# A change to a kernel

A Trainium2 kernel in Tile for eight cores. Each change is traced through the code before it is run; then its result is given, and at the end why.

## The inputs

From the reference program:

~~~python
kernel_name = 'mk_vit_tower_cls_d1_tok_img1024_r4_1e375f'
~~~

The reference program's inputs, by name, type and shape, before any split over the cores:

~~~text
x: bfloat16 [8, 512, 256, 4]
cls_tok: bfloat16 [1, 1, 256]
L0_tok_weight: bfloat16 [256, 4]
L0_tok_weighted_sum: bfloat16 [256, 256]
L0_attn_w_qkv: bfloat16 [768, 256]
L0_attn_b_qkv: bfloat16 [768]
L0_attn_w_out: bfloat16 [256, 256]
L0_attn_b_out: bfloat16 [256]
L0_ffn_W_router: bfloat16 [256, 8]
L0_ffn_W_gate: bfloat16 [8, 256, 512]
L0_ffn_b_gate: bfloat16 [8, 512]
L0_ffn_W_up: bfloat16 [8, 256, 512]
L0_ffn_b_up: bfloat16 [8, 512]
L0_ffn_W_out: bfloat16 [8, 512, 256]
L0_ffn_b_out: bfloat16 [8, 256]
~~~

## The kernel

This version passes the check below. Parts that the changes do not touch are left out, as marked.

~~~python
import numpy as np
import ml_dtypes
# ... lines 3 to 8 stand in the diff
ACT = mybir.ActivationFunctionType
OP = mybir.AluOpType
AX = mybir.AxisListType
NTOK = 513
NP = 528
NQ = 544
NG = 65
TT = 88
E = 8
HALVES = [(0, 257), (257, 271)]
NEWTON = 2
PIECES = [(0, 2), (2, 2), (4, 2)]
def input_shard_spec():
    return {"x": (("core_a", "core_b", "hbm"), None, None, None)}
def _consts():
    q = np.arange(128)
    ident = np.eye(128)
# ... lines 26 to 38 stand in the diff
        tc.tile_pool(name="ps", bufs=4, space=bass.MemoryType.PSUM) as ps,
    ):
        def pst(name, tag="m"):
            return ps.tile([128, 512], F32, name=name, tag=tag, bufs=4 if tag == "m" else 2)
        def psb(name, tag="m"):
            return ps.tile([128, 1024], BF, name=name, tag=tag, bufs=4 if tag == "m" else 2)
# ... lines 45 to 52 stand in the diff
                cc.wait_inc(sem, inc, acquire=[dst[:]])
        for i, (t0, nt) in enumerate(PIECES):
            for t in range(nt):
# ... lines 56 to 62 stand in the diff
        xin = ins["x"].rearrange("a (t p) i d -> p (a t) (i d)", p=128)
        cst = sb.tile([128, cnp.shape[1]], BF, name="cst")
        ws = sb.tile([128, 2, 256], BF, name="ws")
        wd = sb.tile([128, 2, 4], BF, name="wd")
        nc.sync.dma_start(out=wd[:], in_=ins["L0_tok_weight"].rearrange("(k p) d -> p k d", p=128))
        nc.scalar.dma_start(out=cst[:], in_=cdram[:, :])
        nc.sync.dma_start(out=ws[:], in_=ins["L0_tok_weighted_sum"].rearrange("(k p) i -> p k i", p=128))
        for t in range(2):
            pool.dma_start(out=xs[:, t, :], in_=xin[:, t, :])
        for t in range(2, 4):
            nc.sync.dma_start(out=xs[:, t, :], in_=xin[:, t, :])
        ident = cst[:, 0:128]
# ... lines 75 to 80 stand in the diff
        nc.sync.dma_start(out=wqkv[:], in_=ins["L0_attn_w_qkv"].rearrange("(k p) c -> p k c", p=128))
        wor = sb.tile([128, 2, 256], BF, name="wor")
        nc.sync.dma_start(out=wor[:], in_=ins["L0_attn_w_out"].rearrange("(k p) c -> p k c", p=128))
        bqkv = ins["L0_attn_b_qkv"]
        bq = sb.tile([8, 32], BF, name="bq")
        nc.sync.dma_start(out=bq[:], in_=bqkv[0:256].rearrange("(h c) -> h c", c=32))
# ... lines 87 to 89 left out
        nc.sync.dma_start(out=bo[:], in_=ins["L0_attn_b_out"].rearrange("(a c) -> a c", a=1))
        wr = sb.tile([128, 2, 8], BF, name="wr")
        nc.sync.dma_start(out=wr[:], in_=ins["L0_ffn_W_router"].rearrange("(k p) e -> p k e", p=128))
        bgu = sb.tile([64, 128], BF, name="bgu")
        nc.sync.dma_start(out=bgu[0:32, :], in_=ins["L0_ffn_b_gate"].rearrange("e (m p) -> (e m) p", p=128))
        nc.sync.dma_start(out=bgu[32:64, :], in_=ins["L0_ffn_b_up"].rearrange("e (m p) -> (e m) p", p=128))
        bout = sb.tile([8, 256], BF, name="bout")
        nc.sync.dma_start(out=bout[:], in_=ins["L0_ffn_b_out"][:, :])
# ... lines 98 to 103 stand in the diff
        warm = sb.tile([128, 512], BF, name="warm")
        dve.memset(warm[:], 0.0)
        wps = pst("warmps", "acc")
        for _ in range(8):
# ... lines 108 to 113 stand in the diff
        dve.memset(xT[:, :, 0:1], 0.0)
        dve.memset(xT[:, :, NTOK:NP], 0.0)
        hn = sb.tile([128, 2, NQ], BF, name="hn")
        dve.memset(hn[:, :, NP:NQ], 0.0)
        wo = sb.tile([128, 2, 512], BF, name="wo")
# ... lines 119 to 126 left out
        for d in range(4):
            dve.tensor_scalar(out=dg[:, 0, d, :], in0=ident, scalar1=wdf[:, 0, d:d + 1], scalar2=None, op0=OP.mult)
            act.mul(dg[:, 1, d, :], ident, wdf[:, 1, d:d + 1])
        wemb = sb.tile([128, 2, 4, 256], BF, name="wemb")
        for oc in range(2):
            for ic in range(2):
                p = pst("wembp")
                pe.matmul(p[:, :], lhsT=ws[:, oc, ic * 128:(ic + 1) * 128], rhs=dg[:, oc].rearrange("p d o -> p (d o)"), start=True, stop=True)
                eng = act.copy if ic == 0 else dve.tensor_copy
                eng(out=wemb[:, ic, :, oc * 128:(oc + 1) * 128], in_=p[:, :].rearrange("p (d o) -> p d o", d=4))
        h32 = sb.tile([128, 2, NP], F32, name="h32")
        h16 = sb.tile([128, 2, NP], BF, name="h16")
        for t in range(4):
            p = psb("xtp")
            xv = xs[:, t, :].rearrange("p (i d) -> p i d", d=4)
            for ic in range(2):
                for d in range(4):
                    k = ic * 4 + d
                    pe.transpose(p[:, k * 128:(k + 1) * 128], xv[:, ic * 128:(ic + 1) * 128, d], ident)
            eng = act.copy if t % 2 == 1 else dve.tensor_copy
            eng(out=xT[:, :, 1 + t * 128:1 + (t + 1) * 128], in_=p[:, :].rearrange("p (k n) -> p k n", k=8))
        def embed(c0, cn, oc):
            p = pst("hp")
            for k in range(8):
                pe.matmul(p[:, 0:cn], lhsT=wemb[:, k // 4, k % 4, oc * 128:(oc + 1) * 128], rhs=xT[:, k, c0:c0 + cn],
                          start=(k == 0), stop=(k == 7 and c0 > 0), skip_group_check=True)
            if c0 == 0:
                pe.matmul(p[:, 0:1], lhsT=clsr[0:1, oc * 128:(oc + 1) * 128], rhs=onerow[:, 0:1], start=False, stop=True, skip_group_check=True)
            act.copy(out=h16[:, oc, c0:c0 + cn], in_=p[:, 0:cn])
            dve.tensor_copy(out=h32[:, oc, c0:c0 + cn], in_=p[:, 0:cn])
        def ln_var(sq, nt, tag):
            var = pst("var", tag)
            for t in range(nt):
                for oc in range(2):
                    pe.matmul(var[0:TT, t:t + 1], lhsT=sq[:, oc, t * TT:(t + 1) * TT], rhs=ones[:, 0:1], start=(oc == 0), stop=(oc == 1), skip_group_check=True)
            return var
        def ln_rstd(var, nt, rs, y32=None):
            x_ = wk.tile([TT, 6], F32, name="lnx")[:, 0:nt]
            y_ = (wk.tile([TT, 6], F32, name="lny") if y32 is None else y32)[:, 0:nt]
            a_ = wk.tile([TT, 6], F32, name="lna")[:, 0:nt]
            dve.tensor_scalar(out=x_, in0=var[0:TT, 0:nt], scalar1=1e-5, scalar2=None, op0=OP.add)
            yield
            dve.tensor_scalar(out=a_.bitcast(I32), in0=x_.bitcast(I32), scalar1=1, scalar2=None, op0=OP.arith_shift_right)
            yield
            dve.tensor_scalar(out=y_.bitcast(I32), in0=a_.bitcast(I32), scalar1=-1.0, scalar2=float(0x5F3759DF), op0=OP.mult, op1=OP.add)
            yield
            for it in range(NEWTON):
                dve.tensor_tensor(out=a_, in0=y_, in1=y_, op=OP.mult)
                yield
                dve.scalar_tensor_tensor(out=a_, in0=a_, scalar=-0.5, in1=x_, op0=OP.mult, op1=OP.mult)
                yield
                if it == NEWTON - 1:
                    dve.scalar_tensor_tensor(out=rs[:, 0, 0:nt], in0=a_, scalar=1.5, in1=y_, op0=OP.add, op1=OP.mult)
                dve.scalar_tensor_tensor(out=y_, in0=a_, scalar=1.5, in1=y_, op0=OP.add, op1=OP.mult)
                yield
            dve.tensor_tensor(out=rs[:, 1, 0:nt], in0=y_, in1=rs[:, 0, 0:nt], op=OP.subtract)
            yield
        def ln_bcast(rs, t0, nt, tag):
            rb = pst("rb", tag)
            for t in range(nt):
                for k in range(2):
                    pe.matmul(rb[:, t * TT:(t + 1) * TT], lhsT=rs[:, k, t0 + t:t0 + t + 1].to_broadcast([TT, 128]), rhs=ident[0:TT, 0:TT], start=(k == 0), stop=(k == 1), skip_group_check=True)
            return rb[:, 0:nt * TT].unsqueeze(1).to_broadcast([128, 2, nt * TT])
        hc1 = sb.tile([128, 2, NP], F32, name="hc1", tag="hc")
        sq1 = sb.tile([128, 2, NP], BF, name="sq1", tag="sq")
        def mean1(c0, cn):
            mean = pst("mean", "t")
            for oc in range(2):
                pe.matmul(mean[:, 0:cn], lhsT=ones[:], rhs=h16[:, oc, c0:c0 + cn], start=(oc == 0), stop=(oc == 1))
            return mean
        def center1(mean, c0, cn):
            dve.tensor_tensor(out=hc1[:, :, c0:c0 + cn], in0=h32[:, :, c0:c0 + cn], in1=mean[:, 0:cn].unsqueeze(1).to_broadcast([128, 2, cn]), op=OP.subtract)
# ... lines 199 to 203 left out
        ma = mean1(*HALVES[0])
        center1(ma, *HALVES[0])
        embed(*HALVES[1], 1)
        square1(*HALVES[0])
        mb = mean1(*HALVES[1])
# ... lines 209 to 215 stand in the diff
            n = len(grp)
            p = psb("wop", tag)
            for j, (sid, off) in enumerate(grp):
                for oc in range(2):
                    pe.transpose(p[:, j * 256 + oc * 128:j * 256 + (oc + 1) * 128], wo[:, oc, off:off + 128], ident)
            eng(out=wsh[:, a:a + n, :], in_=p[:, 0:n * 256].rearrange("p (s c) -> p s c", s=n))
# ... lines 222 to 225 left out
        for kc in range(2):
            p = psb("wtp", "t")
            for k in range(6):
                pe.transpose(p[:, k * 128:(k + 1) * 128], wqkv[:, k, kc * 128:(kc + 1) * 128], ident)
            wtp.append(p)
        windows(0, act.copy, "acc")
        var1 = ln_var(sq1, 6, "acc")
        for kc, p in enumerate(wtp):
            act.copy(out=wqT[:, kc, :], in_=p[:, 0:256])
            for dup in range(2):
                act.copy(out=wkT[:, kc, :, dup, :], in_=p[:, 256:512].rearrange("c (g d) -> c g d", d=16))
            act.copy(out=wvT[:, kc].rearrange("c d g -> c g d"), in_=p[:, 512:768].rearrange("c (g d) -> c g d", d=16))
        rs1 = wk.tile([TT, 2, 6], BF, name="lnrs")
        lnc = ln_rstd(var1, 6, rs1)
        next(lnc)
        blkf = sb.tile([128, 8], F32, name="blkf")
        dve.tensor_copy(out=blkf[:], in_=blk)
        lq = sb.tile([8, 4, 32], BF, name="lq")
        dve.tensor_copy(out=lq[:], in_=bq[:].unsqueeze(1).to_broadcast([8, 4, 32]))
        next(lnc)
        lk = sb.tile([16, 8, 16], BF, name="lk")
        dve.tensor_copy(out=lk[:], in_=bkv[:, 0, :].unsqueeze(1).to_broadcast([16, 8, 16]))
        lvt = sb.tile([16, 16], BF, name="lvt")
        p = psb("lvp", "acc")
        pe.transpose(p[0:16, 0:16], bkv[:, 1, :], ident[0:16, 0:16])
        dve.tensor_copy(out=lvt[:], in_=p[0:16, 0:16])
        next(lnc)
        par16 = sb.tile([16, 2], F32, name="par16")
        dve.tensor_reduce(out=par16[:], in_=d16[0:16, :].rearrange("p (a t) -> p t a", t=2), axis=AX.X, op=OP.add)
        next(lnc)
        lv = sb.tile([16, 4, 2, 16], BF, name="lv")
        for d2 in range(2):
            dve.tensor_scalar(out=lv[:, :, d2, :], in0=lvt[:].unsqueeze(1).to_broadcast([16, 4, 16]), scalar1=par16[:, d2:d2 + 1], scalar2=None, op0=OP.mult)
            next(lnc)
        pair = sb.tile([16, 8], BF, name="pair")
        dve.tensor_tensor(out=pair[:], in0=d16[0:16, 0:16:2], in1=d16[0:16, 1:16:2], op=OP.add)
        next(lnc)
        bT = sb.tile([128, 32], F32, name="bT")
        p = pst("btp", "acc")
        pe.matmul(p[:, 0:8], lhsT=lq[:].rearrange("k a b -> k (a b)"), rhs=ident[0:8, 0:8], start=True, stop=True, skip_group_check=True)
        pe.matmul(p[:, 8:24], lhsT=lk[:].rearrange("k a b -> k (a b)"), rhs=ident[0:16, 0:16], start=True, stop=True, skip_group_check=True)
        pe.matmul(p[:, 24:32], lhsT=lv[:].rearrange("k a b c -> k (a b c)"), rhs=pair[:], start=True, stop=True, skip_group_check=True)
        dve.tensor_copy(out=bT[:], in_=p[:, 0:32])
        windows(4, act.copy, "t")
        for _ in lnc:
# ... lines 271 to 273 left out
        for oc in range(2):
            pe.matmul(p[:, oc:oc + 1], lhsT=bo[0:1, oc * 128:(oc + 1) * 128], rhs=onerow[:, 0:1], start=True, stop=True, skip_group_check=True)
        dve.tensor_copy(out=boT[:], in_=p[:, 0:2])
        bguT = sb.tile([128, 64], F32, name="bguT")
        p = psb("bgp", "acc")
        pe.transpose(p[:, 0:64], bgu[:, :], ident[0:64, 0:64])
        act.copy(out=bguT[:], in_=p[:, 0:64])
        nident = sb.tile([128, 128], BF, name="nident")
        act.mul(nident[:], ident, -1.0)
        for (t0, nt) in ((0, 3), (3, 3)):
            c0, cn = t0 * TT, nt * TT
            rbb = ln_bcast(rs1, t0, nt, "m")
            dve.tensor_tensor(out=hn[:, :, c0:c0 + cn], in0=hc1[:, :, c0:c0 + cn], in1=rbb, op=OP.mult)
        windows(8, act.copy)
        for oc in range(2):
# ... lines 289 to 323 left out
        def scores(j, half):
            t0, t1 = blocks[j]
# ... lines 326 to 328 left out
            for t in (range(t0, t0 + 3) if half == 0 else range(t0 + 3, t1)):
                for b in range(4):
                    for sp in range(2):
                        g = (2 * t + sp) * 4 + b
                        c = ((t - t0) * 4 + b) * 16
                        pe.matmul(s_[64 * sp:64 * sp + 64, c:c + 16], lhsT=qxv[:, g, :], rhs=kd[:, g, :], start=(t == t0 and b == 0), stop=False,
                                  skip_group_check=True, tile_position=(0, 64 * sp))
        def rowmax(j):
            m = st[j]["m"]
            mx = wk.tile([128, 24], BF, name="smx")
# ... lines 339 to 354 left out
        def transp(j):
# ... lines 356 to 359 left out
            pt = wk.tile([128, 6, 128], BF, name="ptile")
            act.copy(out=pt[:, 0:nb, :], in_=tp[:, 0:nb * 128].rearrange("p (t c) -> p t c", c=128))
            st[j]["pt"] = pt
        def attend(j):
            t0, t1 = blocks[j]
            pt = st[j]["pt"]
            ov = pst("ov", "acc")
            i0, i1 = 4 * t0, min(4 * t1, NG)
            for t in range(t0, t1):
                for k8 in range(8):
# ... lines 370 to 373 left out
                    pe.matmul(ov[64 * s:64 * s + 64, (i - i0) * 16:(i - i0 + 1) * 16], lhsT=vxv[:, kap, :], rhs=pt[:, t - t0, k8 * 16:(k8 + 1) * 16],
                              start=True, stop=True, skip_group_check=True, tile_position=(0, 64 * s))
# ... lines 376 to 381 left out
        def vxd(k):
            dve.tensor_scalar(out=vx[:, :, k, :], in0=vd[:], scalar1=blkf[:, k:k + 1], scalar2=None, op0=OP.mult)
# ... lines 384 to 410 left out
        transp(2)
        oall_copy(0)
        windows(16, dve.tensor_copy)
        oall_copy(1)
        windows(20, dve.tensor_copy)
# ... lines 416 to 426 stand in the diff
        for h in range(16):
            for par in range(2):
                s = (h + 8 * par) % 16
                base = 32 * h + (h + 8 * par) // 16
                jobs.append((h, par, s, base, 33 if par == 0 else 32))
# ... lines 432 to 440 stand in the diff
                for (h, par, sid, r0, nu) in jobs:
                    lo, hi = max(r0, c0), min(r0 + nu, c0 + cn)
                    if lo < hi:
                        a = par + 2 * (lo - r0)
                        n = hi - lo
                        pe.matmul(y[:, yo + lo - c0:yo + hi - c0], lhsT=wsh[:, wpos[sid], oc * 128:(oc + 1) * 128], rhs=oall[:, (h % 2) * 8 + h // 2, a:a + 2 * (n - 1) + 1:2],
                                  start=first, stop=False, skip_group_check=True)
                        first = False
# ... lines 449 to 664 stand in the diff
~~~

## The check

Each version is built for the chip and then run in the instruction-level simulator with its race detector on. The run must end, and the outputs must be finite and agree with the reference within bounds. A version can fail by a data race, a semaphore race, a deadlock, NaN or inf, wrong values, a read of memory that it has not written, or a refusal by the build. The simulator fills memory that was never written with NaN and refuses most reads of bytes that still belong to an earlier tile. Tile gives a tile its slot at its first write; tiles of one tag take their slots in the order in which the code first writes them, while other ready work may be reordered; a deadlock over slots is found when the kernel is built.

## Change 1, to the kernel above

~~~diff
--- before.py
+++ after.py
@@ -3,6 +3,8 @@
 import concourse.bass as bass
 from concourse import mybir
 BF = mybir.dt.bfloat16
+F16 = mybir.dt.float16
+U16 = mybir.dt.uint16
 F32 = mybir.dt.float32
 U32 = mybir.dt.uint32
 I32 = mybir.dt.int32
@@ -26,13 +28,26 @@
     blk = (q[:, None] // 16 == np.arange(8)[None, :]).astype(np.float64)
     iota8 = np.tile(np.arange(8)[None, :], (128, 1))
     d16 = (q[:, None] % 16 == np.arange(16)[None, :]).astype(np.float64)
-    return np.concatenate([ident, blk, iota8, d16], 1).astype(ml_dtypes.bfloat16)
+    tri = (q[:, None] < np.arange(TT)[None, :]).astype(np.float64)
+    i128 = np.tile(q[None, :], (128, 1))
+    i16 = np.tile(np.arange(16)[None, :], (128, 1))
+    ct = np.tile((np.arange(8)[:, None] - np.arange(8)[None, :] + 6).reshape(1, 64), (128, 1))
+    dec = np.tile(np.array([[0] + [-1] * 8]), (128, 1))
+    return np.concatenate([ident, blk, iota8, d16, tri, i128, i16, ct, dec, q[:, None]], 1).astype(ml_dtypes.bfloat16)
+def _consts16():
+    q = np.arange(128)
+    rep2 = 2.0 * (q[:, None] % 16 == q[None, :] % 16)
+    itok = np.tile(np.arange(NP)[None, :], (128, 1))
+    tok = q[:, None] + TT * np.arange(6)[None, :]
+    return np.concatenate([rep2, itok, tok], 1).astype(np.float16)
 def kernel(tc, ins, outs):
     nc = tc.nc
     out = outs[0]
     pe, dve, act, pool = nc.tensor, nc.vector, nc.scalar, nc.gpsimd
     cnp = _consts()
     cdram = nc.inline_tensor(cnp, name="consts_tbl")
+    cnp16 = _consts16()
+    cdram16 = nc.inline_tensor(cnp16, name="consts16_tbl")
     with (
         tc.tile_pool(name="sb", bufs=1) as sb,
         tc.tile_pool(name="wk", bufs=2) as wk,
@@ -45,8 +60,8 @@
         groups8 = [list(range(8))]
         mine = [sb.tile([TT, nt, 256], BF, name=f"mine{i}") for i, (t0, nt) in enumerate(PIECES)]
         with tc.manual_schedule():
-            _compute(tc, nc, ins, cnp, cdram, sb, wk, pst, psb, mine)
-        every = [sb.tile([TT, 8, nt * 256], BF, name=f"every{i}", tag=("u1", "u2", "eC")[i]) for i, (t0, nt) in enumerate(PIECES)]
+            _compute(tc, nc, ins, cnp, cdram, cnp16, cdram16, sb, wk, pst, psb, mine)
+        every = [sb.tile([TT, 8, nt * 256], BF, name=f"every{i}", tag=("u2", "u3", "eC")[i]) for i, (t0, nt) in enumerate(PIECES)]
         with tc.collective(replica_groups=groups8, shared_outs=[ev[:] for ev in every], sems=3) as cc:
             for sem, dst, src in zip(cc.sems, every, mine):
                 inc = cc.remote_dma_broadcast_einops(dst[:], src[:].rearrange("p t f -> p (t f)"), remote_sem=sem, repeat="R p f -> S p R f")
@@ -56,7 +71,7 @@
                 lo = (t0 + t) * TT
                 n = min(TT, NTOK - lo)
                 nc.sync.dma_start(out=out[:, lo:lo + n, :].rearrange("r p f -> p r f"), in_=every[i][0:n, :, t * 256:(t + 1) * 256])
-def _compute(tc, nc, ins, cnp, cdram, sb, wk, pst, psb, mine):
+def _compute(tc, nc, ins, cnp, cdram, cnp16, cdram16, sb, wk, pst, psb, mine):
     pe, dve, act, pool = nc.tensor, nc.vector, nc.scalar, nc.gpsimd
     if True:
         xs = sb.tile([128, 4, 1024], BF, name="xs", tag="u2")
@@ -75,6 +90,14 @@
         blk = cst[:, 128:136]
         iota8 = cst[:, 136:144]
         d16 = cst[:, 144:160]
+        co = 160
+        tri = cst[:, co:co + TT]
+        i128 = cst[:, co + TT:co + TT + 128]
+        co += TT + 128
+        i16 = cst[:, co:co + 16]
+        ctab = cst[:, co + 16:co + 80]
+        dec9 = cst[:, co + 80:co + 89]
+        iop = cst[:, co + 89:co + 90]
         clsr = sb.tile([1, 256], BF, name="clsr")
         nc.sync.dma_start(out=clsr[:], in_=ins["cls_tok"].rearrange("a b c -> (a b) c"))
         wqkv = sb.tile([128, 6, 256], BF, name="wqkv")
@@ -98,6 +121,14 @@
         wg = sb.tile([128, E, 2, 512], BF, name="wg")
         wu = sb.tile([128, E, 2, 512], BF, name="wu")
         wf = sb.tile([128, E, 4, 256], BF, name="wf")
+        c16 = sb.tile([128, cnp16.shape[1]], F16, name="c16")
+        nc.sync.dma_start(out=c16[:], in_=cdram16[:, :])
+        rep2 = c16[:, 0:128]
+        itok = c16[:, 128:128 + NP]
+        tokv = c16[:, 128 + NP:134 + NP]
+        bge = sb.tile([8, 8, 128], BF, name="bge")
+        nc.sync.dma_start(out=bge[:, 0:4, :].rearrange("e m p -> e (m p)"), in_=ins["L0_ffn_b_gate"][:, :])
+        nc.sync.dma_start(out=bge[:, 4:8, :].rearrange("e m p -> e (m p)"), in_=ins["L0_ffn_b_up"][:, :])
         for e0, e1 in ((0, 2), (2, 5), (5, 8)):
             for (w, nm) in ((wg, "W_gate"), (wu, "W_up"), (wf, "W_out")):
                 nc.sync.dma_start(out=w[:, e0:e1].rearrange("p e k m -> p (e k) m"), in_=ins["L0_ffn_" + nm][e0:e1].rearrange("e (k p) m -> p (e k) m", p=128))
@@ -108,6 +139,15 @@
             pe.matmul(wps[:, :], lhsT=warm[:, 0:128], rhs=warm[:, :], start=True, stop=True, skip_group_check=True)
         ones = sb.tile([128, 128], BF, name="ones")
         dve.memset(ones[:], 1.0 / 256.0)
+        nones = sb.tile([128, 128], BF, name="nones")
+        dve.memset(nones[:], -1.0 / 256.0)
+        onesb = sb.tile([TT, TT], BF, name="onesb")
+        dve.memset(onesb[:], 1.0)
+        hnp = sb.tile([128, 3 * NP, 2], BF, name="hnp")
+        pool.memset(hnp[:, 0:NP, :], 0.0)
+        pool.memset(hnp[:, 2 * NP:3 * NP, :], 0.0)
+        o9 = sb.tile([TT, 9], I32, name="o9")
+        pool.memset(o9[:], 0)
         onerow = sb.tile([1, 208], BF, name="onerow")
         dve.memset(onerow[:], 1.0)
         xT = sb.tile([128, 8, NP], BF, name="xT", tag="u3")
@@ -209,7 +249,7 @@
         center1(mb, *HALVES[1])
         square1(*HALVES[1])
         sets = [(s, 128 + 16 * s) for s in range(16)] + [(16 + s, 16 * s - 128) for s in range(9, 16)]
-        wsh = sb.tile([128, 23, 256], BF, name="wsh")
+        wsh = sb.tile([128, 23, 256], BF, name="wsh", tag="wsh")
         wpos = {sid: j for j, (sid, _) in enumerate(sets)}
         def windows(a, eng, tag="t"):
             grp = sets[a:a + 4]
@@ -416,11 +456,9 @@
         attend(2)
         oall_copy(2)
         dve.tensor_scalar(out=oall[:, :, 64], in0=oall[:, :, 64], scalar1=blkf[:, 0:1], scalar2=None, op0=OP.mult)
-        h1 = sb.tile([128, 2, NP], F32, name="h1")
         h1b = sb.tile([128, 2, NP], BF, name="h1b")
         hlo = sb.tile([128, 2, NP], BF, name="hlo")
         hhi = sb.tile([128, 2, NP], BF, name="hhi")
-        hn2 = sb.tile([128, 2, NP], BF, name="hn2")
         hc2 = sb.tile([128, 2, NP], F32, name="hc2", tag="hc")
         sq2 = sb.tile([128, 2, NP], BF, name="sq2", tag="sq")
         jobs = []
@@ -432,9 +470,12 @@
                 if s > 8:
                     jobs.append((h, par, 16 + s, base + 1, 32))
         rows = [(t0 * TT, nt * TT) for (t0, nt) in PIECES]
+        ys = [None] * 3
+        def yview(pi):
+            return ys[pi][:, :].rearrange("p (o n) -> p o n", o=2)[:, :, 0:rows[pi][1]]
         def outproj(pi):
             c0, cn = rows[pi]
-            y = pst("y")
+            y = ys[pi] = pst("y")
             first = True
             for oc in range(2):
                 yo = oc * 256
@@ -449,216 +490,334 @@
                     yield
                 if c0 + cn > NTOK:
                     pe.matmul(y[:, yo + NTOK - c0:yo + cn], lhsT=warm[0:8, 0:128], rhs=warm[0:8, 0:c0 + cn - NTOK], start=False, stop=False, skip_group_check=True)
-            yv = y[:, :].rearrange("p (o n) -> p o n", o=2)[:, :, 0:cn]
-            dve.tensor_tensor(out=h1b[:, :, c0:c0 + cn], in0=yv, in1=h32[:, :, c0:c0 + cn], op=OP.add)
-            dve.tensor_tensor(out=h1[:, :, c0:c0 + cn], in0=yv, in1=h32[:, :, c0:c0 + cn], op=OP.add)
+            dve.tensor_tensor(out=h1b[:, :, c0:c0 + cn], in0=yview(pi), in1=h32[:, :, c0:c0 + cn], op=OP.add)
         def mean2(pi):
             c0, cn = rows[pi]
-            mean = pst("mean", "t")
             for oc in range(2):
-                pe.matmul(mean[:, 0:cn], lhsT=ones[:], rhs=h1b[:, oc, c0:c0 + cn], start=(oc == 0), stop=(oc == 1))
-            return mean
-        def center2(mean, pi):
+                for kc in range(2):
+                    pe.matmul(ys[pi][:, oc * 256:oc * 256 + cn], lhsT=nones[:], rhs=h1b[:, kc, c0:c0 + cn], start=False, stop=(kc == 1), skip_group_check=True)
+        def center2(pi):
             c0, cn = rows[pi]
-            dve.tensor_tensor(out=hc2[:, :, c0:c0 + cn], in0=h1[:, :, c0:c0 + cn], in1=mean[:, 0:cn].unsqueeze(1).to_broadcast([128, 2, cn]), op=OP.subtract)
+            dve.tensor_tensor(out=hc2[:, :, c0:c0 + cn], in0=yview(pi), in1=h32[:, :, c0:c0 + cn], op=OP.add)
+            act.copy(out=hhi[:, :, c0:c0 + cn], in_=hc2[:, :, c0:c0 + cn])
             act.activation(sq2[:, :, c0:c0 + cn], hc2[:, :, c0:c0 + cn], ACT.Square)
-            act.copy(out=hhi[:, :, c0:c0 + cn], in_=hc2[:, :, c0:c0 + cn])
-            pool.tensor_tensor(out=hlo[:, :, c0:c0 + cn], in0=hc2[:, :, c0:c0 + cn], in1=hhi[:, :, c0:c0 + cn], op=OP.subtract)
+        def lowpart(pi):
+            c0, cn = rows[pi]
+            dve.tensor_tensor(out=hlo[:, :, c0:c0 + cn], in0=hc2[:, :, c0:c0 + cn], in1=hhi[:, :, c0:c0 + cn], op=OP.subtract)
+        NV = [TT] * 5 + [NTOK - 5 * TT]
+        mx = sb.tile([TT, 6, 8], F32, name="mx")
+        ix = sb.tile([TT, 6, 8], U32, name="ix")
+        oh = sb.tile([TT, 2, 6, 8], BF, name="oh")
+        ohm = sb.tile([TT, 2, 6, 8], F32, name="ohm")
+        rk = sb.tile([TT, 2, 6], I32, name="rk")
+        rlo = sb.tile([TT, 2, 6], I32, name="rlo")
+        rlf = sb.tile([TT, 2, 6], F32, name="rlf")
+        rhi = sb.tile([TT, 2, 6], I32, name="rhi")
+        w0 = sb.tile([TT, 2, 6], F32, name="w0")
+        asl = sb.tile([TT, 2, 6, 128], F16, name="asl")
+        zps = [None] * 3
+        def logits(pi):
+            p = zps[pi] = pst("lg", "t")
+            for j in range(2):
+                for k in range(4):
+                    t = 2 * pi + j
+                    pe.matmul(p[0:TT, j * 8:j * 8 + 8], lhsT=(hhi, hlo)[k // 2][:, k % 2, t * TT:(t + 1) * TT], rhs=wr[:, k % 2, :], start=(k == 0), stop=(k == 3), skip_group_check=True)
+        def front(pi):
+            p = zps[pi]
+            for j in range(2):
+                dve.max(out=mx[:, 2 * pi + j, :], in_=p[0:TT, j * 8:j * 8 + 8])
+            for j in range(2):
+                dve.max_index(out=ix[:, 2 * pi + j, :], in_max=mx[:, 2 * pi + j, :], in_values=p[0:TT, j * 8:j * 8 + 8])
+            j0 = 2 * pi
+            dve.tensor_tensor(out=oh[:, :, j0:j0 + 2, :], in0=iota8[0:TT, :].unsqueeze(1).unsqueeze(2).to_broadcast([TT, 2, 2, 8]),
+                              in1=ix[:, j0:j0 + 2, 0:2].rearrange("p j k -> p k j").unsqueeze(3).to_broadcast([TT, 2, 2, 8]), op=OP.is_equal)
+        cum = pst("cum", "acc")
+        cst0 = [True]
+        def cmm(o, lhsT, rhs):
+            pe.matmul(o, lhsT=lhsT, rhs=rhs, start=cst0[0], stop=False, skip_group_check=True)
+            cst0[0] = False
+        def cumsum(pi):
+            for j in (2 * pi, 2 * pi + 1):
+                v = NV[j]
+                for k in range(2):
+                    cmm(cum[0:TT, j * 8:j * 8 + 8], tri[0:v, :], oh[0:v, k, j, :])
+                    if j + 1 < 6:
+                        n = 2 * ((j + 2) // 2) - 1 - j if j % 2 == 0 else 0
+                        if n:
+                            cmm(cum[0:TT, (j + 1) * 8:(j + 2) * 8], onesb[0:v, :], oh[0:v, k, j, :])
+                    cmm(cum[0:TT, 64:72], onesb[0:v, :], oh[0:v, k, j, :])
+        def cumahead(pi):
+            j1 = 2 * pi + 2
+            n = 6 - j1
+            for j in (2 * pi, 2 * pi + 1):
+                for k in range(2):
+                    cmm(cum[0:TT, j1 * 8:48].rearrange("p (j e) -> p j e", e=8), onesb[:, :], oh[:, k, j:j + 1, :].to_broadcast([TT, n, 8]))
+        def rank(pi):
+            j0 = 2 * pi
+            js = slice(j0, j0 + 2)
+            cv = cum[0:TT, j0 * 8:j0 * 8 + 16].rearrange("p (j e) -> p j e", e=8).unsqueeze(1).to_broadcast([TT, 2, 2, 8])
+            tmp = wk.tile([TT, 2, 2, 8], F32, name="rtmp")
+            dve.tensor_tensor(out=tmp[:], in0=cv, in1=oh[:, :, js, :], op=OP.mult)
+            yield
+            dve.scalar_tensor_tensor(out=ohm[:, :, js, :], in0=cv, scalar=128.0, in1=oh[:, :, js, :], op0=OP.is_ge, op1=OP.mult)
+            yield
+            dve.tensor_reduce(out=rlf[:, :, js], in_=tmp[:], axis=AX.X, op=OP.add)
+            yield
+            dve.tensor_copy(out=rk[:, :, js], in_=rlf[:, :, js])
+            yield
+            dve.tensor_scalar(out=rlo[:, :, js], in0=rk[:, :, js], scalar1=127, scalar2=None, op0=OP.bitwise_and)
+            dve.tensor_scalar(out=rhi[:, :, js], in0=rk[:, :, js], scalar1=7, scalar2=None, op0=OP.arith_shift_right)
+            yield
+            dve.tensor_tensor(out=w0[:, :, js], in0=ix[:, js, 0:2].rearrange("p j k -> p k j"), in1=rhi[:, :, js], op=OP.add)
+            yield
+            for j in (j0, j0 + 1):
+                for k in range(2):
+                    dve.tensor_scalar(out=asl[:, k, j, :], in0=i128[0:TT, :], scalar1=rlo[:, k, j:j + 1], scalar2=None, op0=OP.is_equal)
+                yield
+        bt = sb.tile([TT, 2, 6, 16], F16, name="bt")
+        btk = sb.tile([TT, 2, 6, 16], F16, name="btk")
+        btw = sb.tile([TT, 2, 6, 16], F16, name="btw")
+        e9 = sb.tile([TT, 9], F32, name="e9")
+        xs_ = sb.tile([128, 16], F32, name="xslot")
+        wsl = sb.tile([128, 16], F32, name="wslot")
+        idx = sb.tile([128, 16, 8], U16, name="idx")
+        eti = sb.tile([TT, 8], I32, name="eti")
+        oht = sb.tile([8, 8], BF, name="oht")
+        biasd = sb.tile([128, 8, 8], F32, name="biasd")
+        hga = sb.tile([128, 16, 128, 2], BF, name="hga", tag="eC")
+        hg = [hga[:, t] for t in range(16)]
+        def slotsum(b):
+            p = pst("xsl")
+            n = 0
+            for j in range(6):
+                for k in range(2):
+                    pe.matmul(p[:, 0:16], lhsT=asl[0:NV[j], k, j, :], rhs=b[0:NV[j], k, j, :], start=(n == 0), stop=(n == 11), skip_group_check=True)
+                    n += 1
+            return p
+        def slots():
+            yi = wk.tile([TT, 8], I32, name="yi")
+            dve.tensor_scalar(out=yi[:], in0=cum[0:TT, 64:72], scalar1=-1.0, scalar2=0.0, op0=OP.add, op1=OP.max)
+            yield
+            dve.tensor_scalar(out=o9[:, 1:9], in0=yi[:], scalar1=7, scalar2=None, op0=OP.arith_shift_right)
+            yield
+            dve.tensor_tensor_scan(out=e9[:], data0=dec9[0:TT, :], data1=o9[:], initial=7.0, op0=OP.add, op1=OP.add)
+            yield
+            tmp = wk.tile([TT, 2, 6, 8], F32, name="stmp")
+            dve.tensor_tensor(out=tmp[:].rearrange("p k j e -> p (k j) e"), in0=ohm[:].rearrange("p k j e -> p (k j) e"), in1=e9[:, 0:8].unsqueeze(1).to_broadcast([TT, 12, 8]), op=OP.mult)
+            yield
+            ts = wk.tile([TT, 2, 6], F32, name="ts")
+            dve.tensor_reduce(out=ts[:], in_=tmp[:], axis=AX.X, op=OP.add)
+            yield
+            dve.tensor_tensor(out=ts[:], in0=ts[:], in1=w0[:], op=OP.add)
+            yield
+            dve.tensor_tensor(out=bt[:].rearrange("p k j s -> p (k j) s"), in0=i16[0:TT, :].unsqueeze(1).to_broadcast([TT, 12, 16]), in1=ts[:].rearrange("p k j -> p (k j)").unsqueeze(2).to_broadcast([TT, 12, 16]), op=OP.is_equal)
+            yield
+            dve.tensor_tensor(out=btk[:], in0=bt[:], in1=tokv[0:TT, :].unsqueeze(1).unsqueeze(3).to_broadcast([TT, 2, 6, 16]), op=OP.mult)
+            yield
+            p = slotsum(btk)
+            xb = wk.tile([128, 16, 8], F16, name="xb")
+            dve.tensor_tensor(out=xb[:], in0=p[:, 0:16].unsqueeze(2).to_broadcast([128, 16, 8]), in1=blk.unsqueeze(1).to_broadcast([128, 16, 8]), op=OP.mult)
+            dve.tensor_copy(out=xs_[:], in_=p[:, 0:16])
+            yield
+            p = pst("idxp", "t")
+            pe.matmul(p[:, 0:128], lhsT=rep2, rhs=xb[:].rearrange("p t g -> p (t g)"), start=True, stop=True, skip_group_check=True)
+            dve.tensor_scalar(out=idx[:].rearrange("p t g -> p (t g)"), in0=p[:, 0:128], scalar1=float(2 * NP), scalar2=None, op0=OP.add)
+            yield
+        def gather(t):
+            pool.indirect_copy(hg[t], hnp[:], idx[:, t, :], i_know_this_is_slow=True)
+        def experts():
+            cmpt = wk.tile([TT, 8, 8], F32, name="cmpt")
+            dve.tensor_tensor(out=cmpt[:], in0=e9[:, 1:9].unsqueeze(1).to_broadcast([TT, 8, 8]), in1=ctab[0:TT, :].rearrange("p (t e) -> p t e", e=8), op=OP.is_le)
+            yield
+            et = wk.tile([TT, 8], F32, name="et")
+            dve.tensor_reduce(out=et[:], in_=cmpt[:], axis=AX.X, op=OP.add)
+            yield
+            dve.tensor_scalar(out=eti[:], in0=et[:], scalar1=7.0, scalar2=None, op0=OP.min)
+            dve.tensor_scalar(out=oht[:], in0=et[0:8, :], scalar1=7.0, scalar2=iopf[0:8, :], op0=OP.min, op1=OP.is_equal)
+            yield
+            p = pst("bdp", "t")
+            for g in range(8):
+                pe.matmul(p[:, g * 8:(g + 1) * 8], lhsT=bge[:, g, :], rhs=oht[:], start=True, stop=True, skip_group_check=True)
+            dve.tensor_copy(out=biasd[:].rearrange("p g t -> p (g t)"), in_=p[:, 0:64])
+            yield
+        ewT = sb.tile([8, NP], BF, name="ewT")
+        ow = sb.tile([TT, 2, 6, 8], BF, name="ow")
+        def weights(y32):
+            nt = 6
+            ex = wk.tile([TT, 6, 8], F32, name="ex")
+            dve.tensor_tensor(out=ex[:], in0=mx[:], in1=mx[:, :, 0:1].to_broadcast([TT, nt, 8]), op=OP.subtract)
+            yield
+            dve.tensor_tensor(out=ex[:], in0=ex[:], in1=y32[:].unsqueeze(2).to_broadcast([TT, nt, 8]), op=OP.mult)
+            th = wk.tile([TT, 6, 8], F32, name="th")
+            act.activation(th[:], ex[:], ACT.Tanh, scale=0.5)
+            yield
+            dn = wk.tile([TT, 6, 8], F32, name="dn")
+            dve.tensor_scalar(out=dn[:], in0=th[:], scalar1=-0.5, scalar2=0.5, op0=OP.mult, op1=OP.add)
+            yield
+            dve.reciprocal(out=dn[:], in_=dn[:])
+            yield
+            dve.tensor_scalar(out=ex[:], in0=dn[:], scalar1=-1.0, scalar2=None, op0=OP.add)
+            yield
+            z = wk.tile([TT, 6], F32, name="z")
+            dve.tensor_reduce(out=z[:], in_=ex[:], axis=AX.X, op=OP.add)
+            yield
+            den = wk.tile([TT, 6], F32, name="den")
+            dve.scalar_tensor_tensor(out=den[:], in0=z[:], scalar=1e-8, in1=dn[:, :, 1], op0=OP.mult, op1=OP.add)
+            yield
+            dve.reciprocal(out=den[:], in_=den[:])
+            yield
+            w12 = wk.tile([TT, 2, 6], F32, name="w12")
+            dve.tensor_tensor(out=w12[:], in0=ex[:, :, 0:2].rearrange("p j k -> p k j"), in1=den[:].unsqueeze(1).to_broadcast([TT, 2, 6]), op=OP.mult)
+            yield
+            dve.tensor_tensor(out=btw[:], in0=bt[:], in1=w12[:].unsqueeze(3).to_broadcast([TT, 2, 6, 16]), op=OP.mult)
+            yield
+            dve.tensor_tensor(out=ow[:], in0=oh[:], in1=w12[:].unsqueeze(3).to_broadcast([TT, 2, 6, 8]), op=OP.mult)
+            yield
+            p = slotsum(btw)
+            dve.tensor_copy(out=wsl[:], in_=p[:, 0:16])
+            yield
+            for pi in range(3):
+                c0, cn = rows[pi]
+                p = pst("ewtp", "t")
+                for j in range(2):
+                    for k in range(2):
+                        pe.matmul(p[0:8, j * TT:(j + 1) * TT], lhsT=ow[:, k, 2 * pi + j, :], rhs=ident[0:TT, 0:TT], start=(k == 0), stop=(k == 1), skip_group_check=True)
+                act.copy(out=ewT[:, c0:c0 + cn], in_=p[0:8, 0:cn])
+                yield
         def ln2_hn(rs, pi):
             c0, cn = rows[pi]
             rbb = ln_bcast(rs, 2 * pi, 2, "t")
-            yield
-            dve.tensor_tensor(out=hn2[:, :, c0:c0 + cn], in0=hc2[:, :, c0:c0 + cn], in1=rbb, op=OP.mult)
-            yield
-        ewT = sb.tile([8, NP], BF, name="ewT")
-        ewb = sb.tile([128, E, NP], BF, name="ewb", tag="u3")
-        def logits():
-            p = pst("lg", "t")
-            for j in range(6):
-                for k in range(4):
-                    pe.matmul(p[0:TT, j * 8:j * 8 + 8], lhsT=(hhi, hlo)[k // 2][:, k % 2, j * TT:(j + 1) * TT], rhs=wr[:, k % 2, :], start=(k == 0), stop=(k == 3), skip_group_check=True)
-            return p[0:TT, 0:48].rearrange("p (t e) -> p t e", e=8)
-        ohw = []
-        def routing(lgp, y32):
-            nt = 6
-            lg = wk.tile([TT, 6, 8], F32, name="lg")[:, 0:nt, :]
-            dve.tensor_tensor(out=lg, in0=lgp, in1=y32[:].unsqueeze(2).to_broadcast([TT, 6, 8]), op=OP.mult)
-            yield
-            mx = wk.tile([TT, 6, 8], F32, name="mx")[:, 0:nt, :]
-            ix = wk.tile([TT, 6, 8], U32, name="ix")[:, 0:nt, :]
-            for j in range(nt):
-                dve.max(out=mx[:, j, :], in_=lg[:, j, :])
-            yield
-            ex = wk.tile([TT, 6, 8], F32, name="ex")[:, 0:nt, :]
-            dve.tensor_tensor(out=ex, in0=mx, in1=mx[:, :, 0:1].to_broadcast([TT, nt, 8]), op=OP.subtract)
-            th = wk.tile([TT, 6, 8], F32, name="th")[:, 0:nt, :]
-            act.activation(th, ex, ACT.Tanh, scale=0.5)
-            for j in range(nt):
-                dve.max_index(out=ix[:, j, :], in_max=mx[:, j, :], in_values=lg[:, j, :])
-            yield
-            ixf = wk.tile([TT, 6, 2], F32, name="ixf")[:, 0:nt, :]
-            dve.tensor_copy(out=ixf, in_=ix[:, :, 0:2])
-            dn = wk.tile([TT, 6, 8], F32, name="dn")[:, 0:nt, :]
-            dve.tensor_scalar(out=dn, in0=th, scalar1=-0.5, scalar2=0.5, op0=OP.mult, op1=OP.add)
-            yield
-            dve.reciprocal(out=dn, in_=dn)
-            io = iota8[0:TT, :].unsqueeze(1).to_broadcast([TT, nt, 8])
-            ohs = []
-            for k in range(2):
-                oh = wk.tile([TT, 6, 8], F32, name=f"oh{k}")[:, 0:nt, :]
-                dve.tensor_tensor(out=oh, in0=io, in1=ixf[:, :, k:k + 1].to_broadcast([TT, nt, 8]), op=OP.is_equal)
-                ohs.append(oh)
-            yield
-            dve.tensor_scalar(out=ex, in0=dn, scalar1=-1.0, scalar2=None, op0=OP.add)
-            yield
-            z = wk.tile([TT, 6], F32, name="z")[:, 0:nt]
-            dve.tensor_reduce(out=z, in_=ex, axis=AX.X, op=OP.add)
-            yield
-            den = wk.tile([TT, 6], F32, name="den")[:, 0:nt]
-            dve.scalar_tensor_tensor(out=den, in0=z, scalar=1e-8, in1=dn[:, :, 1], op0=OP.mult, op1=OP.add)
-            yield
-            dve.reciprocal(out=den, in_=den)
-            yield
-            w12 = wk.tile([TT, 6, 2], F32, name="w12")[:, 0:nt, :]
-            dve.tensor_tensor(out=w12, in0=ex[:, :, 0:2], in1=den.unsqueeze(2).to_broadcast([TT, nt, 2]), op=OP.mult)
-            yield
-            for k in range(2):
-                ow = sb.tile([TT, 6, 8], BF, name=f"ow{k}")
-                dve.tensor_tensor(out=ow[:], in0=ohs[k], in1=w12[:, :, k:k + 1].to_broadcast([TT, nt, 8]), op=OP.mult)
-                ohw.append(ow)
-            yield
-        def ew_transpose(pi):
-            c0, cn = rows[pi]
-            p = pst("ewtp", "t")
-            for j in range(2):
-                for k in range(2):
-                    pe.matmul(p[0:8, j * TT:(j + 1) * TT], lhsT=ohw[k][:, 2 * pi + j, :], rhs=ident[0:TT, 0:TT], start=(k == 0), stop=(k == 1), skip_group_check=True)
-            dve.tensor_copy(out=ewT[:, c0:c0 + cn], in_=p[0:8, 0:cn])
-        def ewbcast(e, c0, cn):
-            p = pst("ewbp", "t")
-            for j in range(2):
-                pe.matmul(p[:, j * 256:j * 256 + cn], lhsT=ident[0:8, e + j:e + j + 1].to_broadcast([8, 128]), rhs=ewT[:, c0:c0 + cn], start=True, stop=True, skip_group_check=True)
-            act.copy(out=ewb[:, e:e + 2, c0:c0 + cn], in_=p[:, :].rearrange("p (j n) -> p j n", j=2)[:, :, 0:cn])
+            dve.tensor_tensor(out=hnp[:, NP + c0:NP + c0 + cn, :].rearrange("p n k -> p k n"), in0=hc2[:, :, c0:c0 + cn], in1=rbb, op=OP.mult)
+            yield
         def run(g, n=None):
             k = 0
             for _ in g:
                 k += 1
                 if n is not None and k >= n:
                     return
+        def zip_run(*gs):
+            gs = list(gs)
+            while gs:
+                for g in list(gs):
+                    try:
+                        next(g)
+                    except StopIteration:
+                        gs.remove(g)
+        dummy = []
+        def warmup(n):
+            if not dummy:
+                dummy.append(pst("warmps"))
+            for _ in range(n):
+                pe.matmul(dummy[0][:, :], lhsT=warm[:, 0:128], rhs=warm[:, :], start=True, stop=True, skip_group_check=True)
+        iopf = sb.tile([128, 1], F32, name="iopf")
+        pool.tensor_copy(out=iopf[:], in_=iop)
         run(outproj(0))
         g1 = outproj(1)
-        run(g1, 47)
-        mean = mean2(0)
-        center2(mean, 0)
+        run(g1, 30)
+        mean2(0)
+        center2(0)
         run(g1)
         g2 = outproj(2)
-        run(g2, 47)
-        mean = mean2(1)
-        center2(mean, 1)
+        lowpart(0)
+        run(g2, 30)
+        mean2(1)
+        logits(0)
+        center2(1)
+        front(0)
         run(g2)
-        mean = mean2(2)
-        center2(mean, 2)
+        cumsum(0)
+        cumahead(0)
+        lowpart(1)
+        mean2(2)
+        logits(1)
+        center2(2)
+        front(1)
+        warmup(1)
+        cumsum(1)
+        cumahead(1)
+        lowpart(2)
+        run(rank(0))
+        logits(2)
         var = ln_var(sq2, 6, "acc")
-        lgp = logits()
-        wps2 = pst("warmps", "acc")
-        for _ in range(4):
-            pe.matmul(wps2[:, :], lhsT=warm[:, 0:128], rhs=warm[:, :], start=True, stop=True, skip_group_check=True)
+        front(2)
+        warmup(1)
+        cumsum(2)
         rs2 = wk.tile([TT, 2, 6], BF, name="lnrs")
         y32 = wk.tile([TT, 6], F32, name="y32")
-        run(ln_rstd(var, 6, rs2, y32))
-        run(ln2_hn(rs2, 0))
-        def background():
-            rt = routing(lgp, y32)
-            next(rt)
-            yield
-            next(rt)
-            yield
-            yield from ln2_hn(rs2, 1)
-            yield from rt
+        warmup(2)
+        def norm2():
+            yield from ln_rstd(var, 6, rs2, y32)
             for pi in range(3):
-                for _ in range((8, 2, 2)[pi]):
-                    yield
-                if pi == 1:
-                    yield from ln2_hn(rs2, 2)
-                ew_transpose(pi)
-                yield
-        groups = [(pi, e, mc) for pi in range(3) for e in range(E) for mc in range(4)]
-        accs = {}
-        pend = []
-        tasks = [background()]
-        def step(n):
-            for _ in range(n):
-                while tasks:
-                    try:
-                        next(tasks[0])
-                        break
-                    except StopIteration:
-                        tasks.pop(0)
-        def finish_piece(pi):
-            t0, nt = PIECES[pi]
+                yield from ln2_hn(rs2, pi)
+        nrm = norm2()
+        run(rank(1))
+        rk2 = rank(2)
+        run(rk2, 2)
+        zip_run(slots(), rk2, nrm)
+        for t in range(16):
+            gather(t)
+        warmup(6)
+        zip_run(experts(), weights(y32))
+        _, regs = nc.values_load_multi_w_load_instructions(eti[0:1, 0:8], engines=[mybir.EngineType.PE], min_val=0, max_val=7,
+                                                           skip_runtime_bounds_check_because="the expert index is a count of eight comparisons, clamped to 7")
+        eoa = sb.tile([128, 16, 256], BF, name="eoa", tag="wsh")
+        sma = sb.tile([128, 16, NP], BF, name="sma", tag="u1")
+        eo = [eoa[:, t, :] for t in range(16)]
+        sm = [sma[:, t, :] for t in range(16)]
+        hus = {}
+        sgs = {}
+        def wsel(w, t, a, sl):
+            if t < 8:
+                return w[:, t, a, sl]
+            return w[:, bass.ds(regs[t - 8], 1), a, sl].rearrange("p a b -> p (a b)")
+        def bias(t, g):
+            if t < 8:
+                c = (g // 4) * 32 + t * 4 + g % 4
+                return bguT[:, c:c + 1]
+            return biasd[:, g, t - 8:t - 7]
+        def gates(t):
+            p = pst("pg")
+            for mc in range(4):
+                for kc in range(2):
+                    pe.matmul(p[:, mc * 128:(mc + 1) * 128], lhsT=wsel(wg, t, kc, slice(mc * 128, (mc + 1) * 128)), rhs=hg[t][:, :, kc], start=(kc == 0), stop=(kc == 1), skip_group_check=True)
+            sg = sgs[t] = wk.tile([128, 4, 128], BF, name="sg", bufs=3)
+            for mc in range(4):
+                act.activation(sg[:, mc, :], p[:, mc * 128:(mc + 1) * 128], ACT.Silu, bias=bias(t, mc))
+        def ups(t):
+            p = pst("pu")
+            for mc in range(4):
+                for kc in range(2):
+                    pe.matmul(p[:, mc * 128:(mc + 1) * 128], lhsT=wsel(wu, t, kc, slice(mc * 128, (mc + 1) * 128)), rhs=hg[t][:, :, kc], start=(kc == 0), stop=(kc == 1), skip_group_check=True)
+            hu = hus[t] = wk.tile([128, 4, 128], BF, name="hu", bufs=3)
+            for mc in range(4):
+                dve.scalar_tensor_tensor(out=hu[:, mc, :], in0=p[:, mc * 128:(mc + 1) * 128], scalar=bias(t, 4 + mc), in1=sgs[t][:, mc, :], op0=OP.add, op1=OP.mult)
+        def down(t):
+            p = pst("eop", "acc")
+            for mc in range(4):
+                pe.matmul(p[:, 0:256], lhsT=hus[t][:, mc, :], rhs=wsel(wf, t, mc, slice(0, 256)), start=(mc == 0), stop=(mc == 3), skip_group_check=True)
+            act.copy(out=eo[t], in_=p[:, 0:256])
+        def spread(t):
+            dve.tensor_scalar(out=sm[t], in0=itok, scalar1=xs_[:, t:t + 1], scalar2=wsl[:, t:t + 1], op0=OP.is_equal, op1=OP.mult)
+        for t in range(16):
+            gates(t)
+            if t >= 2:
+                down(t - 2)
+            ups(t)
+            spread(t)
+        down(14)
+        down(15)
+        for pi, (t0, nt) in enumerate(PIECES):
             c0, cn = rows[pi]
+            acc = pst("acc", "m")
+            for dc in range(2):
+                pe.matmul(acc[:, dc * 256:dc * 256 + cn], lhsT=bout[:, dc * 128:(dc + 1) * 128], rhs=ewT[:, c0:c0 + cn], start=(dc == 0), stop=False, skip_group_check=True)
+            for t in range(16):
+                for dc in range(2):
+                    pe.matmul(acc[:, dc * 256:dc * 256 + cn], lhsT=eo[t][:, dc * 128:(dc + 1) * 128], rhs=sm[t][:, c0:c0 + cn], start=False, stop=(t == 15), skip_group_check=True)
             fo = wk.tile([128, 2, 176], BF, name="fo")
-            dve.tensor_tensor(out=fo[:, :, 0:cn], in0=accs[pi][:, :].rearrange("p (o n) -> p o n", o=2)[:, :, 0:cn], in1=h1[:, :, c0:c0 + cn], op=OP.add)
-            yield
+            dve.tensor_tensor(out=fo[:, :, 0:cn], in0=acc[:, :].rearrange("p (o n) -> p o n", o=2)[:, :, 0:cn], in1=h1b[:, :, c0:c0 + cn], op=OP.add)
             p = psb("fot", "t")
             for j in range(nt):
                 for dc in range(2):
                     pe.transpose(p[0:TT, j * 256 + dc * 128:j * 256 + (dc + 1) * 128], fo[:, dc, j * TT:(j + 1) * TT], ident)
             act.copy(out=mine[pi][:], in_=p[0:TT, 0:nt * 256].rearrange("p (t c) -> p t c", t=nt))
-            yield
-        ready = []
-        def scale():
-            pi, e, mc, hu = pend.pop(0)
-            c0, cn = rows[pi]
-            ht = wk.tile([128, 176], BF, name="ht", bufs=6)
-            (pool if pi == 0 and mc % 2 else dve).tensor_tensor(out=ht[:, 0:cn], in0=hu[:, 0:cn], in1=ewb[:, e, c0:c0 + cn], op=OP.mult)
-            ready.append((pi, e, mc, ht))
-        def drain():
-            pi, e, mc, ht = ready.pop(0)
-            c0, cn = rows[pi]
-            if e == 0 and mc == 0:
-                accs[pi] = pst("acc", "acc")
-                for dc in range(2):
-                    pe.matmul(accs[pi][:, dc * 256:dc * 256 + cn], lhsT=bout[:, dc * 128:(dc + 1) * 128], rhs=ewT[:, c0:c0 + cn], start=(dc == 0), stop=False, skip_group_check=True)
-            last = e == E - 1 and mc == 3
-            for dc in range(2):
-                pe.matmul(accs[pi][:, dc * 256:dc * 256 + cn], lhsT=wf[:, e, mc, dc * 128:(dc + 1) * 128], rhs=ht[:, 0:cn], start=False, stop=last, skip_group_check=True)
-            if mc == 0 and e % 2 == 0 and e + 2 < E:
-                ewbcast(e + 2, c0, cn)
-            if mc == 1 and e == E - 1 and pi < 2:
-                ewbcast(0, *rows[pi + 1])
-            if last:
-                tasks.append(finish_piece(pi))
-        LAG = 14
-        for gi, (pi, e, mc) in enumerate(groups):
-            c0, cn = rows[pi]
-            pg = pst("pgu")
-            for wi, w in enumerate((wg, wu)):
-                for kc in range(2):
-                    pe.matmul(pg[:, wi * 256:wi * 256 + cn], lhsT=w[:, e, kc, mc * 128:(mc + 1) * 128], rhs=hn2[:, kc, c0:c0 + cn], start=(kc == 0), stop=(kc == 1), skip_group_check=True)
-            sg = wk.tile([128, 176], BF, name="sg", bufs=3)
-            col = e * 4 + mc
-            act.activation(sg[:, 0:cn], pg[:, 0:cn], ACT.Silu, bias=bguT[:, col:col + 1])
-            while len(ready) > 1:
-                drain()
-            lag = LAG if gi < 60 else max(3, LAG - (gi - 60) // 2)
-            while len(pend) >= lag:
-                scale()
-            step(1)
-            hu = wk.tile([128, 176], BF, name="hu", bufs=LAG + 4)
-            if pi == 0 and gi % 2 == 1:
-                ub = wk.tile([128, 176], BF, name="ub")
-                act.activation(ub[:, 0:cn], pg[:, 256:256 + cn], ACT.Identity, bias=bguT[:, 32 + col:33 + col])
-                dve.tensor_tensor(out=hu[:, 0:cn], in0=ub[:, 0:cn], in1=sg[:, 0:cn], op=OP.mult)
-            else:
-                dve.scalar_tensor_tensor(out=hu[:, 0:cn], in0=pg[:, 256:256 + cn], scalar=bguT[:, 32 + col:33 + col], in1=sg[:, 0:cn], op0=OP.add, op1=OP.mult)
-            pend.append((pi, e, mc, hu))
-            step(1)
-            if gi == LAG - 2:
-                ewbcast(0, *rows[0])
-        while pend or ready:
-            while ready:
-                drain()
-            if pend:
-                scale()
-        step(100)
~~~

### Trace

1. Hunks in order.
   - Imports add F16 and U16.
   - `_consts` grows from 160 to 466 columns. `_consts16` adds `rep2`, `itok`, `tok`.
   - `every` moves to tags u2, u3, eC.
   - `c16`, `bge`, `nones`, `onesb`, `hnp` [128,3·528,2] and `o9` are added. `wsh` gains a tag.
   - `h1` and `hn2` go. `outproj` keeps three PSUM tiles in `ys`, and `mean2` accumulates into them.
   - Routing becomes counts in `cum` (tag acc), slot sums and a Pool gather into `hga` (eC).
   - The expert loop runs 16 slots of 128, eight with register-chosen weights. `eoa` takes wsh's slot and `sma` takes u1.

2. Constant offsets. tri 160:248, i128 248:376, i16 376:392, ctab 392:456, dec9 456:465, iop 465:466. Widths 88+128+16+64+9+1 = 306, plus 160 = 466. Integers stay at or below 127, exact in bf16. The fp16 table holds at most 440+127 = 567, also exact.

3. Does `mean2` add onto `ys` correctly? `outproj` starts only on its first matmul. The Trainium skill's PSUM page says a later write overwrites where the bit is clear and adds where it is set. All 176 columns of both halves are to be written, pads by `warm[0:8, 0:128]`, so bits are set when `lhsT=nones[:] ... start=False` arrives. The result is y − mean(h1b), and `center2` adds h32. The `h1b` read precedes in program order, and Tile orders the pair on that bank.

4. Tag m has four slots: y0, y1, y2, `dummy`. The fifth is `xsl` in `slots()`, which needs y0; y0's last read is `center2(0)`, far earlier. The second `xsl` takes y1, `pg` y2. dummy's last write is `warmup(6)`, before `pu`. No cycle. `run(g1, 30)` leaves the generator alive because `g1` still names it.

5. Tag acc has two slots: `cum`, then `var`. Both end in the `zip_run` of slots and norm; `eop` comes later. Tag t: each `lg` is read by its `front` before the third is written. That closes.

6. Counts. Only the first `cmm` has start, clearing bits over quadrants 0–2 of the bank; later 88-row writes cover the same quadrants. First trip j=0: n = 2·1−1−0 = 1, so column block 1 gets j=0's totals. `cumahead(0)` adds j=0,1 to blocks 2–5. j=2: n=1, block 3. `cumahead(1)` adds to 4, 5. j=4: n=1, block 5; j=5: `j + 1 < 6` fails. NV[5] = 513−440 = 73, so pads are not counted. `rank(0)` runs after `cumsum(0)`, `rank(1)` after `cumahead(0)`, and `rank(2)` after `cumsum(2)`.

7. Is the slot number right? The scan gives e9[e] = 7 − e + (overflow tiles before e). For rank ≥ 128, slot = e + rhi + e9[e] = 7 + prefix + rhi, so 8 + prefix at rhi=1. For rank < 128, `ohm` is zero and slot = e. Overflow tiles: two experts with 513 each give 512>>7 = 4 each, 8 in all, last slot 15. The expert of slot 8+t counts the e with prefix ≤ t, which is `e9[:,1+e] <= t - e + 6`, the printed `ct`. It agrees.

8. Does `slots()` outrun `rk2` inside `zip_run`? `run(rk2, 2)` has issued `tmp` and `ohm`. Round 1 issues rlf, round 2 rk, round 3 rlo and rhi, round 4 w0, rounds 5 and 6 asl for j=4 and 5. `slots` reads ohm in round 4, w0 in round 6 and asl in round 9. Every read follows its write.

9. Gather indices. `xb` keeps the token of row q in column q//16; `rep2` sums rows with equal q%16, doubled. So idx[p,t,g] = 2·X[16g+p%16,t] + 1056. As flat elements of `hnp` this is (528+tok)·2, the start of the token's pair, highest 1056+1024+1 = 2081, below 3168. Read as row numbers, 1056+1024 would pass 1584. The factor 2 and offset 2·NP fit only element units, and the output [128,128,2] takes two elements each. The Trainium skill does not say which unit the instruction uses; the code's arithmetic is consistent with one reading. Empty rows take token 0 with weight 0, so they add nothing.

10. Are all gathered bytes written? `norm2` runs `ln2_hn` for pi 0–2, columns 0–527, before `gather(0)` in the code. The outer thirds are zeroed by Pool. `hnp` is SBUF, legal for Pool; idx is written by DVE and Tile orders it. Each Q7 core reads its own 16 partitions.

11. Operand legality. `rlo` is an I32 pointer scalar; the Trainium skill's VectorE page says a [P,1] operand may be any 1-, 2- or 4-byte dtype. `scalar1=7.0, scalar2=iopf` mixes an immediate with fp32, and `iopf` is written before `experts()` runs. Each two-input DVE op has at most one PSUM input, with start partition 0 throughout. Patterns have at most three free dims. Reduces write fp32.

12. Weights. `mx` is now unscaled; `ex` is multiplied by `y32`, equal to the old scaled difference. rstd is positive, so the order is unchanged. `y32` is final after `nrm`. exp from tanh is the old formula. `btw` selects each weight per slot.

13. Expert loop. t=0: `pg`, `sg`, `pu`, `hu`. t=2: `down(0)` reads hus[0] before `hu` 2. With three buffers, `hu` 3 reuses slot 0 after `down(0)`, and so on to `down(14)`, `down(15)`. `wsel` for t≥8 uses PE registers loaded from `eti`, clamped to 7, and only matmuls use them. biasd matches: bge 0:4 gate, 4:8 up.

14. Aliases. eoa is 8192 B in wsh's 11776; wsh's last read is `outproj(2)`. hga and every[2] are both 8192 B. u1's earlier users stand in omitted lines, so its size and last reader cannot be totalled. h1, hn2, ewb and the 18 `hu` buffers go while about as much arrives.

15. Remote writes land in eC, which now holds `hga` until the last `ups`. `every` is declared in `shared_outs` of the collective, whose ready signals Tile issues, and its local accesses come after `_compute`.

16. Final sum. acc starts at dc=0 of `bout`, dc=1 overwrites clear bits, and 16 slots add. The residual is now bf16 h1b instead of fp32, a rounding of the same order as the output's own.

17. Weighing. No fault is established. The riskiest access is the Pool gather by `idx`; `scalar1=float(2 * NP)` with `rep2` of 2.0 closes it for element units, and the three-fold `hnp` keeps it in range. Remaining doubt is on the gather's unit and operand checks of the builder. The forecast is a pass.

Verdict before the run: it passes the check (chance of passing: 70 in 100).

### Result

The version passed the check.

## Why change 1 passed

A near version read memory that it had not written, or went out of bounds:

~~~text
concourse.bass_interp.WorkerFailure: Worker process crashed during simulation: 1 (exit code 1), 2 (exit code 1), 3 (exit code 1), 4 (exit code 1), 5 (exit code 1), 6 (exit code 1), 7 (exit code 1), 8 (exit code 1)
Worker 1 raised RuntimeError: Attempt to read data for sbuf tensor w0_1136 (id: 97) accessed memory that's partially uninitialized
(The other workers' errors are in this exception's `raised`, and on stderr.)
~~~

From that version to this one:

~~~diff
--- before.py
+++ after.py
@@ -751,6 +751,8 @@
                 yield from ln2_hn(rs2, pi)
         nrm = norm2()
-        run(rank(1), 5)
-        zip_run(rank(2), slots(), nrm)
+        run(rank(1))
+        rk2 = rank(2)
+        run(rk2, 2)
+        zip_run(slots(), rk2, nrm)
         for t in range(16):
             gather(t)
~~~

The near version broke in how the generators are driven. `slots()` reads `w0` and `asl` for all six token tiles, and each `rank(pi)` fills only two.

`run(rank(1))` exhausts its generator, so tiles 2 and 3 are complete. `run(rk2, 2)` stops after `ohm`, but the name `rk2` keeps the generator alive, and `zip_run(slots(), rk2, nrm)` finishes it. There `w0` is written in round 4 and `asl` in rounds 5 and 6. `slots()` reads `w0` in round 6 and `asl` in round 9.

The near version had `run(rank(1), 5)`. `run` returns at the fifth yield, just after `rlo` and `rhi`. No name holds that generator, so it never resumes. Its sixth stage, `dve.tensor_tensor(out=w0[:, :, js], ...)`, and its `asl` writes for tiles 2 and 3 are never issued. `slots()` then adds the whole of `w0[:]`, which matches the message: `w0_1136` "partially uninitialized". `rank(0)` and `rank(2)` had filled the rest; `zip_run(rank(2), slots(), nrm)` stepped `rank(2)` first, also in time.

The rule comes from the code: a partly run generator issues its remaining writes only if something resumes it.

On a chip. No chip run of this version is shown, and a pass in the simulator leaves that open.

The trace in hindsight. The forecast was right. Step 8 decided the order of `slots()` and `rk2`: recounted, `w0` is written in round 4 and read in round 6, `asl` is written in rounds 5 and 6 and read in round 9. 

The trace took `rank(1)` as complete without asking who writes tiles 2 and 3, the bytes the near version lacked. Step 4 had already noted that a name keeps a stopped generator alive.

The result settles, for this simulator, step 9's doubt about the gather unit and step 17's about the builder's operand checks. Step 14 rested on omitted u1 lines and an estimated space balance; the build accepted it.

To carry over. When a change drives a Python generator for a limited number of steps, check that a name keeps it and that later code resumes it, then count rounds so that every tile's write precedes the first whole-tensor read.
